# A change to a kernel

A Trainium2 kernel in raw Bass. Each change is traced through the code before it is run; then its result is given, and at the end why.

## The inputs

From the reference program:

~~~python
kernel_name = 'mk_lm_tower_d1_tok_ids768_r4_5d4cfe'
~~~

The reference program's inputs, by name, type and shape:

~~~text
x: int32 [16, 128]
mask_BS_i1_0: int32 [16, 128]
pos_BS: int32 [16, 128]
L0_tok_word_emb: float32 [30522, 192]
L0_tok_pos_emb: float32 [128, 192]
L0_tok_type_emb: float32 [2, 192]
L0_tok_gamma: float32 [192]
L0_tok_beta: float32 [192]
L0_attn_in_proj_weight: float32 [576, 192]
L0_attn_in_proj_bias: float32 [576]
L0_attn_logit_scale: float32 [12, 1, 1]
L0_attn_head_scale: float32 [12, 1, 1]
L0_attn_out_w: float32 [192, 192]
L0_attn_out_b: float32 [192]
L0_ffn_Wqk: float32 [192, 384]
L0_ffn_bqk: float32 [384]
L0_ffn_Wv: float32 [3, 192, 64]
L0_ffn_bv: float32 [3, 64]
L0_ffn_conv_w: float32 [64, 1, 3]
L0_ffn_conv_b: float32 [64]
L0_ffn_glob: float32 [4, 64]
L0_ffn_pos_bias: float32 [64, 64]
L0_ffn_Wg1: float32 [192, 32]
L0_ffn_bg1: float32 [32]
L0_ffn_Wg2: float32 [32, 3]
L0_ffn_bg2: float32 [3]
L0_ffn_Wp: float32 [192, 192]
L0_ffn_bp: float32 [192]
~~~

## The kernel

This version passes the check below. Parts that the changes do not touch are left out, as marked.

~~~python
from contextlib import ExitStack
import concourse.bass as bass
from concourse import mybir
ALU = mybir.AluOpType
ACT = mybir.ActivationFunctionType
AX = mybir.AxisListType
F32 = mybir.dt.float32
F32R = mybir.dt.float32r
F16 = mybir.dt.float16
BF16 = mybir.dt.bfloat16
I32 = mybir.dt.int32
U32 = mybir.dt.uint32
P = 128
# ... lines 14 to 17 left out
def block_kernel(nc, word_ids, type_ids, pos_ids, word_emb, pos_emb, type_emb, gamma, beta,
# ... lines 19 to 21 left out
    C = word_emb.shape[1]
    T = word_ids.shape[1]
    H = logit_scale.shape[0]
    D = C // H
    L = out.shape[0]
    NPOS = P // L
    E = b_g2.shape[0]
    HD = C // E
    G1 = b_g1.shape[0]
    CB = C - P
    NG = 3
    J = H // 2
    U = L // 2
    NQKV = 3 * C
# ... lines 36 to 39 left out
    NW2 = 3 * C + G1
# ... lines 41 to 46 stand in the diff
            return ctx.enter_context(nc.sbuf_tensor(name, shape, dt))
        def pb(name, shape, dt=F32):
            return ctx.enter_context(nc.psum_tensor(name, shape, dt))
        def sem(name):
            return ctx.enter_context(nc.semaphore(name))
        def two(name, shape, dt=F32):
# ... lines 53 to 67 stand in the diff
        ident_h = sb("ident_h", [P, P], F16)
        ident_b = sb("ident_b", [P, P], BF16)
        minus_half = sb("minus_half", [P, 2 * H])
        keep_in = sb("keep_in", [P, 4 * P], F16)
        eps = sb("eps", [P, 3])
        own_pos = sb("own_pos", [P, NPOS], F16)
# ... lines 74 to 80 stand in the diff
        wo_f = sb("wo_f", [P, 2, C])
        wo_s = sb("wo_s", [P, 2, C])
# ... lines 83 to 89 left out
        conv_c = sb("conv_c", [HD, 4])
        wg2_b = sb("wg2_b", [P, E, G1])
# ... lines 92 to 100 stand in the diff
        rs1 = two("rs1", [P, 1])
        nrg = two("nrg", [P, C])
        st2 = two("st2", [P, 6])
# ... lines 104 to 110 stand in the diff
        ssq = two("ssq", [P, 2 * H])
        ssc = two("ssc", [P, 2 * H])
        seed = two("seed", [P, 2 * H])
# ... lines 114 to 119 left out
        rnk = two("rnk", [P, 2 * H])
        unit = two("unit", [P, 2 * C])
        qks = two("qks", [P, 2 * H, 4 * D], F16)
# ... lines 123 to 139 stand in the diff
        LAST = 6
        LO = LAST + 2
        s_ids = sem("ids_loaded")
        s_tabs = sem("tables_loaded")
        s_zero = sem("weights_zeroed")
        s_win = sem("w_in_loaded")
# ... lines 146 to 148 left out
        s_pc = sem("pool_constants")
        s_id = sem("identities_copied")
        s_own = sem("own_positions_built")
# ... lines 152 to 167 stand in the diff
        s_ln2 = sem("rstd2_done")
        s_xn = sem("xn_done")
        s_nd = sem("stats2_dve")
# ... lines 171 to 177 stand in the diff
        s_rn = sem("rnorm_done")
# ... lines 179 to 181 left out
        s_unit = sem("unit_done")
# ... lines 183 to 189 stand in the diff
        s_mx = sem("max_done")
# ... lines 191 to 194 left out
        s_pv = sem("pv_done")
# ... lines 196 to 202 left out
        s_h1 = sem("h1_done")
# ... lines 204 to 211 left out
        p_xl = two("p_xl", [P, 2, 2 * P], F32R)
# ... lines 213 to 219 stand in the diff
        g_lg = sb("g_lg", [P, L * E])
# ... lines 221 to 238 left out
        p_ri = two("p_ri", [P, 2 * E])
# ... lines 240 to 246 stand in the diff
        q_xT = sem("p_x_transposed")
# ... lines 248 to 251 left out
        q_qe = sem("p_qk_copied")
# ... lines 253 to 275 left out
        pQ = [psT, psS]
# ... lines 277 to 283 left out
        def wait(eng, s, value):
            if not isinstance(value, int) or value > 0:
                eng.wait_ge(s, value)
        def steps(eng, stages, n, last, enter=None):
            for s in range(n + last):
                if enter and s == last + 2:
                    enter()
                stages(s, s % 2, lambda off: 0 <= s - off < n)
# ... lines 292 to 296 left out
        pvt = psD[:, 0:NG * P]
        pvo = pvt.rearrange("p (h x) -> p h x", x=SLOT)
# ... lines 299 to 312 stand in the diff
            hs16 = head_scale.rearrange("h a b -> h (a b)")
            sp.dma_start(hs_col[:, 0:1], hs16[0:P // D, :].unsqueeze(1).broadcast_to([P // D, D, 1])).then_inc(s_wop, 16)
            sp.dma_start(hs_col[0:CB, 1:2], hs16[P // D:H, :].unsqueeze(1).broadcast_to([H - P // D, D, 1])).then_inc(s_wop, 16)
            sp.dma_start(wp_f[:, 0, :], w_p[0:P, :]).then_inc(s_wop, 16)
            sp.dma_start(wp_f[0:CB, 1, :], w_p[P:C, :]).then_inc(s_wop, 16)
# ... lines 318 to 321 left out
            for e in range(E):
                dst = slice(2 * C + e * HD, 2 * C + (e + 1) * HD)
# ... lines 324 to 343 left out
            steps(sp, stages2, U, 2)
            for b in range(2):
# ... lines 346 to 374 stand in the diff
                pool.affine_select(out=mm_own[:, p, :], in_=mm_own[:, p, :], compare_op=ALU.is_ge, fill=0.0,
                                   base=L * r0, pattern=[[1, P]], channel_multiplier=-L).then_inc(s_mm, 1)
                wait(pool, s_mm, 4 * p)
                pool.affine_select(out=mm_sel[:], in_=mm_sel[:], compare_op=ALU.not_equal, fill=1.0,
                                   base=-64 * p, pattern=[[-1, J], [0, P]], channel_multiplier=1).then_inc(s_mm, 1)
                pool.wait_ge(s_mm, 4 * p + 1)
                pool.affine_select(out=mm_own[:, p, :], in_=mm_own[:, p, :], compare_op=ALU.is_ge, fill=0.0,
                                   base=L - 1 - L * r0, pattern=[[-1, P]], channel_multiplier=L).then_inc(s_mm, 1)
                pool.wait_ge(s_mm, 4 * p + 3)
                pool.affine_select(out=mm_own[:, p, :], in_=mm_own[:, p, :], compare_op=ALU.not_equal, fill=MASK_K,
                                   base=-(r0 + NPOS), pattern=[[0, P]], channel_multiplier=1).then_inc(s_mm, 1)
            def causal_mask():
                pool.affine_select(out=causal[:], in_=causal[:], compare_op=ALU.is_ge, fill=CAUSAL_OFF, base=0,
                                   pattern=[[0, 2], [-1, P]], channel_multiplier=1).then_inc(s_cz, 1)
# ... lines 389 to 396 left out
            def rnorm(t, b):
# ... lines 398 to 409 left out
                pool.tensor_tensor(nwt_q[:], nwt_y[:], qk_scale[:], ALU.mult).then_inc(s_nw, 1)
                wait(pool, s_nw, 8 * t + 5)
                pool.tensor_tensor(nwt_v[:], nwt_u[:], nwt_y[:], ALU.mult).then_inc(s_nw, 1)
                wait(pool, s_nw, 8 * t + 7)
                pool.tensor_scalar(nwt_w[:], nwt_v[:], -0.5, 1.5, ALU.mult, ALU.add).then_inc(s_nw, 1)
# ... lines 415 to 430 stand in the diff
                if on(1):
                    wait(pool, s_nd, 2 * s)
# ... lines 433 to 442 stand in the diff
                if isinstance(s, int) and s < LO:
                    if s == 0:
                        mask_rows(0)
# ... lines 446 to 453 stand in the diff
                    pool.wait_ge(q_kz, 1)
            steps(pool, stages, T, LAST)
# ... lines 456 to 470 left out
                    gate(s - 2, b)
# ... lines 472 to 482 stand in the diff
                act.wait_ge(s_w2, 16 * 17)
                act.activation(w2_hi[:], w2_f[:], ACT.Copy).then_inc(s_w2h, 1)
# ... lines 485 to 499 stand in the diff
                if isinstance(t, int) and t == 0:
                    act.wait_ge(s_sb, 1)
                act.activation(seed[b][:], ssc[b][:].bitcast(I32), ACT.Exp, bias=seed_bias[:, 0:1], scale=-HALF_LN2 / BITS).then_inc(s_sd, 1)
# ... lines 503 to 535 left out
            def stages(s, b, on):
# ... lines 537 to 557 left out
                if on(4):
# ... lines 559 to 565 stand in the diff
                    late_setup()
            steps(act, stages, T, LAST)
# ... lines 568 to 571 left out
            def p_qkcopy(u, b):
# ... lines 573 to 577 left out
                k01 = pQ[b][:, 0, 2 * P:4 * P].rearrange("p (a n) -> p a n", a=2)
                k2 = pQ[b][HD:P, 1, 0:2 * P]
                f = float(HD) ** -0.5
# ... lines 581 to 587 stand in the diff
                    r = slice(HD * e, HD * (e + 1))
                    act.activation(k[r, 0:2, P * e:P * (e + 1)], k01[r, :, :], ACT.Copy, scale=f).then_inc(q_qe, 1)
                for a in range(2):
                    r = slice(HD * a, HD * (a + 1))
                    act.activation(q2[r, :], pQ[b][0:HD, 1, P * a:P * (a + 1)], ACT.Copy).then_inc(q_qe, 1)
# ... lines 593 to 644 left out
                    p_ytcopy(s - 1, 1 - b)
# ... lines 646 to 652 stand in the diff
            dve.memset(hs_col[:], 1.0).then_inc(s_zero, 1)
            dve.memset(eps[:, 0:2], 1e-5)
            dve.memset(eps[:, 2:3], 1e-12)
# ... lines 656 to 662 stand in the diff
                dve.memset(qks[b][:].rearrange("p h x -> p (h x)").bitcast(U32), 0)
                dve.memset(nmx[b][:].bitcast(U32), 0)
            dve.memset(mm_own[:], MASK_K).then_inc(s_zero, 1)
# ... lines 666 to 681 stand in the diff
                        dve.tensor_scalar(qks[b][:, h0_:h0_ + H, 3 * D:3 * D + NPOS],
                                          own_pos[:].unsqueeze(1).broadcast_to([P, H, NPOS]), f, None, ALU.mult).then_inc(s_qm, 1)
                    dve.memset(qks[b][:, 0:H, 3 * D + NPOS:3 * D + NPOS + 1], -MASK_Q).then_inc(s_qm, 1)
                    dve.memset(qks[b][:, H:2 * H, 3 * D + NPOS:3 * D + NPOS + 1], MASK_K).then_inc(s_qm, 1)
                    for p in range(2):
                        o = 64 * p + J
# ... lines 688 to 705 stand in the diff
                dve.memset(qk_scale[:, H:2 * H], KEY_SCALE).then_inc(s_qsc, 1)
            def mask_sums():
                dve.wait_ge(s_mm, 8)
                dve.tensor_tensor(mm_sum[:], mm_own[:, 0, :], mm_own[:, 1, :], ALU.add).then_inc(s_mm, 1)
                dve.wait_ge(s_mm, 9)
                dve.tensor_tensor(mm_lhs[:], mm_sel[:], mm_sum[:].unsqueeze(1).broadcast_to([P, J, P]), ALU.add).then_inc(s_mm, 1)
            def late_setup():
                dve.wait_ge(s_wop, 16 * 8)
                for c in range(2):
                    dve.tensor_scalar(wo_s[:, c, :], wo_f[:, c, :], hs_col[:, c:c + 1], None, ALU.mult).then_inc(s_ws, 1)
# ... lines 716 to 741 stand in the diff
                dve.scalar_tensor_tensor(h0[:, bass.ds(t, 1), :].rearrange("p a c -> p (a c)"), nrg[b][:], rs1[b][:, 0:1], beta_b[:],
                                         ALU.mult, ALU.add).then_inc(s_aff, 1)
            def stats2(t, b):
                wait(dve, s_aff, 2 * t + 2)
                wait(dve, s_ln2, 2 * t - 2)
                dve.bn_stats(st2[b][:], h0[:, bass.ds(t, 1), :].rearrange("p a c -> p (a c)")).then_inc(s_nd, 1)
                wait(dve, s_nd, 2 * t + 1)
                dve.bn_aggr(mv2[b][:], st2[b][:]).then_inc(s_nd, 1)
# ... lines 750 to 756 stand in the diff
                dve.tensor_reduce(ssq[b][:], sq[b][:].rearrange("p (h d) -> p h d", d=D), AX.X, ALU.add).then_inc(s_ss, 1)
# ... lines 758 to 764 left out
            def maxima(t, b, g):
                wait(dve, s_sc, 3 * t + g + 1)
                wait(dve, s_mT, t - 1)
                dst = nmx[b][:].rearrange("q (p x) -> q p x", p=2)[:, :, 2 * g:2 * g + 2]
                dve.tensor_reduce(dst, psS[:, :, 0:2 * P].rearrange("q p (j c) -> q p j c", j=2), AX.X, ALU.max,
                                  negate=True).then_inc(s_mx, 1)
            def attn_out(t, b):
# ... lines 772 to 775 left out
                dve.tensor_tensor(oa[b][:, 0:C].rearrange("p (h d) -> p h d", d=D), pvo[:, :, 0:D],
                                  rsum[b][:].unsqueeze(2).broadcast_to([P, H, D]), ALU.mult).then_inc(s_oa, 1)
            def residual(t, b):
# ... lines 779 to 816 stand in the diff
                    if s == 3:
                        mask_sums()
# ... lines 819 to 825 stand in the diff
            def p_stats_end(u, b):
                for a in range(2):
                    if isinstance(u, int):
                        wait(dve, q_st, 4 * u + 1 + a)
                    dve.bn_aggr(p_mv[b][:, a, :], p_st[b][:, a, :]).then_inc(q_st, 1)
            def p_norm(u, b):
                wait(dve, q_rs, 2 * u + 2)
                wait(dve, q_xT, u - 1)
                for a in range(2):
                    dve.tensor_scalar(p_xn[b][:, a, 0:C], hb[:, bass.ds(2 * u + a, 1), :].rearrange("p a c -> p (a c)"), p_mv[b][:, a, 0:1],
                                      p_rs[b][:, a:a + 1], ALU.subtract, ALU.mult).then_inc(q_xn, 1)
            def p_lo(u, b):
                wait(dve, q_hi, u + 1)
# ... lines 839 to 845 stand in the diff
                wait(dve, q_cv, 2 * u + 1)
                dve.scalar_tensor_tensor(c[:, :, 0:P - 1], q0[:, :, 1:P], conv_c[:, 2:3], c[:, :, 0:P - 1], ALU.mult, ALU.add).then_inc(q_cv, 1)
            def p_logits(u, b):
                wait(dve, q_gp, u + 1)
                dve.tensor_reduce(g_lg[:, bass.ds(2 * E * u, 2 * E)], p_rw[b][:].rearrange("p a e g -> p (a e) g"), AX.X, ALU.add).then_inc(q_lg, 1)
# ... lines 851 to 955 left out
# ... lines 956 to 995 stand in the diff
# ... lines 996 to 998 left out
                for i in range(4):
                    h0_ = (i // 2) * H + 4 * g + 2 * (i % 2)
                    m = pe.transpose(trb[:, i * P:(i + 1) * P], qks[b][:, h0_:h0_ + 2, :].rearrange("p h x -> p (h x)"), ident_h[:])
                m.then_inc(s_tr, 1)
# ... lines 1003 to 1008 stand in the diff
                        m = pe.matmul(psS[:, p, j * P:(j + 1) * P], qkt[b][r, g, j, :], qkt[b][r, g, 2 + j, :], start=True, stop=True)
                m.then_inc(s_sc, 1)
            def max_transpose(t, b):
                wait(pe, s_mx, 3 * t + 3)
# ... lines 1013 to 1025 left out
                m.then_inc(s_st, 1)
# ... lines 1027 to 1037 stand in the diff
                wait(pe, s_pvc, t + 1)
# ... lines 1039 to 1041 left out
            def out_transpose(t, b):
                wait(pe, s_oa, t + 1)
                for c in range(2):
                    m = pe.transpose(psD[:, c * P:(c + 1) * P], oa[b][:, c * P:(c + 1) * P], ident[:])
# ... lines 1046 to 1108 stand in the diff
                    pe.wait_ge(s_h1, T)
# ... lines 1110 to 1204 left out
def kernel(**inputs):
# ... lines 1206 to 1212 left out
    def by_tile(ids):
        return ids.reshape(seqs, positions // near, near).transpose(1, 2, 0)
# ... lines 1215 to 1227 stand in the diff
    laid['b_qk'] = a['L0_ffn_bqk'][order]
    laid['w_g2'] = a['L0_ffn_Wg2'].T
    for name, key in (('w_v', 'Wv'), ('b_v', 'bv'), ('conv_w', 'conv_w'), ('conv_b', 'conv_b'), ('w_g1', 'Wg1'),
                      ('b_g1', 'bg1'), ('b_g2', 'bg2'), ('w_p', 'Wp'), ('b_p', 'bp')):
        laid[name] = a['L0_ffn_' + key]
# ... lines 1233 to 1243 left out
~~~

## The check

Each version is built for the chip and then run in the instruction-level simulator with its race detector on. The run must end, and the outputs must be finite and agree with the reference within bounds. A version can fail by a data race, a semaphore race, a deadlock, NaN or inf, wrong values, a read of memory that it has not written, or a refusal by the build. The simulator fills memory that was never written with NaN and refuses most reads of bytes that still belong to an earlier tile. The race detector takes semaphore waits and drains, with what follows from them, as order. Queue order serves between TensorE's matmuls and transposes, except in the row-tile case below; on another engine it does not order a compute instruction's write after an earlier compute instruction's read, whatever the distance. It also counts as data races, when nothing orders them, two engines on one PSUM bank and 32-partition quadrant, reads included; two matmuls from different row tiles of one tiling mode into one bank and quadrant; and two Pool instructions in which different Q7 cores both read or both write the same 16 partitions, the cores being counted from each operand's start partition. A wait on an engine's compute instruction covers its earlier compute instructions. Most reads of SBUF or PSUM bytes last written under another tensor's name are refused, padding included.

## Change 1, to the kernel above

~~~diff
--- before.py
+++ after.py
@@ -41,6 +41,8 @@
     DA = D + 1
     SLOT = 32
     HG = H // NG
+    QV = NQKV // 2
+    NV = 6
     ctx = ExitStack()
     with ctx:
         def sb(name, shape, dt=F32):
@@ -53,15 +55,14 @@
             return [sb(f"{name}{i}", shape, dt) for i in range(2)]
         ids_w = sb("ids_w", [P, T], I32)
         ids_t = sb("ids_t", [P, T], I32)
-        type_f = sb("type_f", [P, T])
-        pos_row_i = sb("pos_row_i", [P, T * P], I32)
-        iota_p = sb("iota_p", [P, 1])
+        ids_p = sb("ids_p", [P, T], I32)
+        ids_c = sb("ids_c", [P, T], I32)
+        pos_0 = sb("pos_0", [P, C])
+        type_0 = sb("type_0", [P, C])
         pos_tab = sb("pos_tab", [P, C])
         type_tab = sb("type_tab", [P, 2, C])
-        type_diff = sb("type_diff", [P, C])
-        pos_tab0 = sb("pos_tab0", [P, C])
-        pos_parts = sb("pos_parts", [P, 3, C], BF16)
-        pos_rest = sb("pos_rest", [P, 1, C])
+        pos_type = sb("pos_type", [P, 2, C])
+        pos_type_d = nc.dram_tensor("pos_type_d", (2 * P, C), F32, kind="Internal").ap()
         gamma_b = sb("gamma_b", [P, C])
         beta_b = sb("beta_b", [P, C])
         ident = sb("ident", [P, P])
@@ -74,7 +75,9 @@
         lscale = sb("lscale", [P, H])
         lscale_min = sb("lscale_min", [P, H])
         qk_scale = sb("qk_scale", [P, 2 * H])
-        wi_f = sb("wi_f", [P, 2, NQKV])
+        wi_f = sb("wi_f", [P, 2, QV])
+        wi_r = sb("wi_r", [P, QV])
+        wl_f = sb("wl_f", [P, 2, QV])
         w2_f = sb("w2_f", [P, 2, NW2])
         w2_hi = sb("w2_hi", [P, 2, NW2], F32R)
         w2_lo = sb("w2_lo", [P, 2, NW2], F32R)
@@ -92,9 +95,6 @@
         bg2_b = sb("bg2_b", [P, E])
         word = sb("word", [P, T, C])
         h0 = sb("h0", [P, T, C])
-        onehot = two("onehot", [P, P], BF16)
-        emb_a = two("emb_a", [P, C])
-        emb_b = two("emb_b", [P, C])
         st1 = two("st1", [P, 6])
         mv1 = two("mv1", [P, 2])
         ve1 = two("ve1", [P, 1])
@@ -104,7 +104,7 @@
         mv2 = two("mv2", [P, 2])
         ve2 = two("ve2", [P, 1])
         rs2 = two("rs2", [P, 1])
-        xn = two("xn", [P, 2 * P])
+        xn = two("xn", [P, C])
         xt = two("xt", [P, 2, P])
         qkf = two("qkf", [P, 2 * C])
         sq = two("sq", [P, 2 * C])
@@ -123,17 +123,17 @@
         qkt = two("qkt", [P, NG, 4, P], F16)
         nmx = two("nmx", [P, P], F16)
         nmt = two("nmt", [P, P], F16)
-        vnew = two("vnew", [P, C])
-        vaug = two("vaug", [P, H, SLOT])
+        vaug = [sb(f"vaug{i}", [P, H, SLOT]) for i in range(NV)]
         et = two("et", [P, J, 2, P])
         pvs = two("pvs", [P, NG * P])
         rsum = two("rsum", [P, H])
         oa = two("oa", [P, 2 * P])
         ot = two("ot", [P, 2, P])
         h1t = two("h1t", [P, C])
-        psA = pb("psA", [P, 512])
+        psAC = pb("psAC", [P, 2, 512])
+        psA = psAC[:, 0, :]
+        psC = psAC[:, 1, :]
         psB = pb("psB", [P, 512])
-        psC = pb("psC", [P, 512])
         psD = pb("psD", [P, 512])
         psS = pb("psS", [P, 2, 512])
         psT = pb("psT", [P, 2, 512])
@@ -152,16 +152,19 @@
         s_qm = sem("mask_columns_built")
         s_qsc = sem("logit_scales")
         s_tb = sem("tables_added")
-        s_pp = sem("position_parts")
+        s_wc = sem("w_in_centred")
         s_one = sem("ones_columns")
         s_mm = sem("mask_rows_built")
         s_cz = sem("causal_built")
         s_ws = sem("w_out_scaled")
         s_w2h = sem("w2_high")
         s_w2l = sem("w2_low")
-        s_word = [sem(f"word_rows_{i}") for i in range(LO + 1)]
-        s_oh = sem("onehot_built")
-        s_pos = sem("pos_rows_out")
+        s_idx = sem("other_ids_loaded")
+        s_cix = sem("table_index")
+        s_ptd = sem("position_type_table_stored")
+        s_row0 = sem("first_tile_rows")
+        s_word = [sem(f"word_rows_{i}") for i in range(T)]
+        s_pt = [sem(f"position_type_rows_{i}") for i in range(T)]
         s_e1 = sem("embed_dve")
         s_ln1 = sem("rstd1_done")
         s_aff = sem("affine_done")
@@ -171,7 +174,6 @@
         s_qc = sem("qk_copied")
         s_xT = sem("x_transposed")
         s_xc = sem("x_t_copied")
-        s_qk = sem("qk_done")
         s_qkv = sem("qkv_done")
         s_sq = sem("squares_done")
         s_ss = sem("square_sums")
@@ -183,7 +185,6 @@
         s_uh = sem("unit_hi")
         s_ul = sem("unit_lo")
         s_v = sem("v_copied")
-        s_va = sem("v_augmented")
         s_tr = sem("qk_transposed")
         s_qkt = sem("qkt_copied")
         s_sc = sem("scores_done")
@@ -213,7 +214,7 @@
         q_all = sb("q_all", [P, U, 2 * P])
         q2_all = sb("q2_all", [P, U, P])
         k_bd = sb("k_bd", [P, U, 3, 2 * P])
-        q0_raw = [pos_row_i[0:HD, 2 * P * i:2 * P * (i + 1)].bitcast(F32) for i in range(2)]
+        q0_raw = two("q0_raw", [HD, 2 * P])
         v_all = word[:].rearrange("p t c -> p (t c)").rearrange("p (k d) -> p k d", d=HD)
         p_rl = two("p_rl", [P, 2, G1])
         p_rw = two("p_rw", [P, 2, E, G1])
@@ -240,7 +241,7 @@
         p_fc = two("p_fc", [P, 2 * E])
         p_sum = two("p_sum", [P, 2 * E])
         p_yt = two("p_yt", [P, 2, 2 * P])
-        p_o = [x[:].rearrange("p (a n) -> p a n", a=2) for x in qkf]
+        p_o = [x[:].rearrange("p (a n) -> p a n", a=2) for x in sq]
         q_st = sem("p_stats")
         q_rs = sem("p_rstd")
         q_xn = sem("p_xn_done")
@@ -299,14 +300,16 @@
         @block.sync
         def _(sp):
             sp.dma_start(ids_w[:], word_ids).then_inc(s_ids, 16)
-            sp.dma_start(pos_row_i[:], pos_ids.partition_broadcast(P)).then_inc(s_tabs, 16)
+            sp.dma_start(ids_p[:], pos_ids).then_inc(s_idx, 16)
             sp.dma_start(type_tab[:].rearrange("p a c -> p (a c)"),
                          type_emb.rearrange("a c -> (a c)").partition_broadcast(P)).then_inc(s_tabs, 16)
-            sp.dma_start(wi_f[:, 0, :], w_in[0:P, :]).then_inc(s_win, 16)
-            sp.wait_ge(s_zero, 1)
-            sp.dma_start(wi_f[0:CB, 1, :], w_in[P:C, :]).then_inc(s_win, 16)
-            sp.dma_start(wi_f[CB:CB + 1, 1, :], b_in.unsqueeze(0)).then_inc(s_win, 16)
-            sp.wait_ge(s_zero, 3)
+            sp.dma_start(wi_f[:].rearrange("p a n -> p (a n)"), w_in[0:P, :]).then_inc(s_win, 16)
+            for p in range(2):
+                half = slice(p * QV, (p + 1) * QV)
+                sp.dma_start(wi_r[p * CB:(p + 1) * CB - 1, :], w_in[P:C - 1, half]).then_inc(s_win, 16)
+                sp.dma_start(wi_r[(p + 1) * CB - 1:(p + 1) * CB, :], b_in[half].unsqueeze(0)).then_inc(s_win, 16)
+            sp.dma_start(wl_f[:].rearrange("p a n -> p (a n)"), w_in[C - 1, :].partition_broadcast(P)).then_inc(s_win, 16)
+            sp.wait_ge(s_zero, 2)
             sp.dma_start(wo_f[:, 0, :], w_out[0:P, :]).then_inc(s_wop, 16)
             sp.dma_start(wo_f[0:CB, 1, :], w_out[P:C, :]).then_inc(s_wop, 16)
             sp.dma_start(wo_f[CB:CB + 1, 1, :], b_out.unsqueeze(0)).then_inc(s_wop, 16)
@@ -346,29 +349,42 @@
                 sp.wait_ge(s_out[b], 16 * (U // 2))
         @block.gpsimd
         def _(pool):
-            pool.iota(iota_p[:], pattern=[[0, 1]], base=0, channel_multiplier=1,
-                      allow_small_or_imprecise_dtypes=True).then_inc(s_pc, 1)
             pool.memset(ident[:], 0.0).then_inc(s_pc, 1)
-            pool.wait_ge(s_pc, 2)
+            pool.wait_ge(s_pc, 1)
             pool.affine_select(out=ident[:], in_=ident[:], compare_op=ALU.not_equal, fill=1.0, base=0,
                                pattern=[[-1, P]], channel_multiplier=1).then_inc(s_pc, 1)
+            def rows_of(dst, table, ids, t, done):
+                pool.indirect_dma_start(dst, None, table, bass.IndirectOffsetOnAxis(ids[:, t:t + 1].bitcast(U32), 0)).then_inc(done, 16)
+            def gather(t):
+                rows_of(word[:, t, :], word_emb, ids_w, t, s_word[t])
+            def gather_pt(t):
+                if t == 1:
+                    pool.wait_ge(s_cix, 1)
+                    pool.wait_ge(s_ptd, 16)
+                pool.wait_ge(s_word[t], 16)
+                pool.indirect_dma_start(word[:, t, :], None, pos_type_d,
+                                        bass.IndirectOffsetOnAxis(ids_c[:, t:t + 1].bitcast(U32), 0),
+                                        compute_op=ALU.add).then_inc(s_pt[t], 16)
             pool.wait_ge(s_ids, 16)
-            def gather(t):
-                pool.indirect_dma_start(
-                    word[:, t, :], None, word_emb,
-                    bass.IndirectOffsetOnAxis(ids_w[:, t:t + 1].bitcast(U32), 0)).then_inc(s_word[min(t, LO)], 16)
-            for t in range(2):
+            gather(0)
+            pool.wait_ge(s_idx, 32)
+            rows_of(pos_0[:], pos_emb, ids_p, 0, s_pt[0])
+            rows_of(type_0[:], type_emb, ids_t, 0, s_pt[0])
+            for t in range(1, 3):
                 gather(t)
             pool.memset(own_pos[:], 1.0).then_inc(s_pc, 1)
-            pool.wait_ge(s_pc, 4)
+            pool.wait_ge(s_pc, 3)
             pool.affine_select(out=own_pos[:], in_=own_pos[:], compare_op=ALU.is_ge, fill=0.0, base=0,
                                pattern=[[-L, NPOS]], channel_multiplier=1).then_inc(s_pc, 1)
-            pool.wait_ge(s_pc, 5)
+            pool.wait_ge(s_pc, 4)
             pool.affine_select(out=own_pos[:], in_=own_pos[:], compare_op=ALU.is_ge, fill=0.0, base=L - 1,
                                pattern=[[L, NPOS]], channel_multiplier=-1).then_inc(s_own, 1)
-            for t in range(2, 8):
+            for t in range(3, 6):
                 gather(t)
-            LATER_WORDS = ((8,), (9, 10), (), (11, 12), (13,), (14,), (15,), ())
+            gather_pt(1)
+            gather_pt(2)
+            LATER_WORDS = ((6, 7), (8, 9), (10, 11), (12, 13), (14, 15))
+            LATER_ROWS = ((3,), (4,), (5,), (6,), (7,), (8,), (9,), (10,), (11,), (12,), (13,), (14,), (15,))
             def mask_rows(p):
                 pool.wait_ge(s_zero, 6)
                 r0 = 64 * p + J
@@ -415,16 +431,12 @@
                 wait(pool, s_nw, 8 * t + 8)
                 wait(pool, s_unit, t - 1)
                 pool.tensor_tensor(rnk[b][:], nwt_w[:], nwt_q[:], ALU.mult).then_inc(s_rn, 1)
-            def augment_v(t, b):
-                wait(pool, s_v, t + 1)
-                wait(pool, s_pv, 3 * (t - 1))
-                pool.tensor_copy(vaug[b][:, :, 0:D], vnew[b][:].rearrange("p (h d) -> p h d", d=D)).then_inc(s_va, 1)
             def unit_lo(t, b):
                 wait(pool, s_uh, 2 * t + 2)
                 u = unit[b][:].rearrange("p (h d) -> p h d", d=D)
                 pool.tensor_tensor(qks[b][:, 0:H, D:2 * D], u[:, 0:H, :], qks[b][:, 0:H, 0:D], ALU.subtract).then_inc(s_ul, 1)
                 pool.tensor_tensor(qks[b][:, H:2 * H, 2 * D:3 * D], u[:, H:2 * H, :], qks[b][:, H:2 * H, 0:D], ALU.subtract).then_inc(s_ul, 1)
-            pool.wait_ge(s_zero, 4)
+            pool.wait_ge(s_zero, 3)
             def stages(s, b, on):
                 if on(2):
                     squares(s - 2, b)
@@ -433,10 +445,8 @@
                     rstd(ve2[1 - b], rs2[1 - b], mv2[1 - b], eps[:, 0:1], s_ln2, s - 1)
                 if on(2):
                     rnorm(s - 2, b)
-                if on(3):
-                    augment_v(s - 3, 1 - b)
-                if on(0):
-                    wait(pool, s_e1, 4 * s + 4)
+                if on(0):
+                    wait(pool, s_e1, 2 * s + 2)
                     rstd(ve1[b], rs1[b], mv1[b], eps[:, 2:3], s_ln1, s)
                 if on(3):
                     unit_lo(s - 3, 1 - b)
@@ -446,8 +456,12 @@
                         causal_mask()
                     if s == 1:
                         mask_rows(1)
+                if s < len(LATER_WORDS):
                     for t in LATER_WORDS[s]:
                         gather(t)
+                if s < len(LATER_ROWS):
+                    for t in LATER_ROWS[s]:
+                        gather_pt(t)
                 if isinstance(s, int) and s == T + 2:
                     pool.wait_ge(s_ul, 2 * T)
                     pool.memset(k_bd[:], 0.0).then_inc(q_kz, 1)
@@ -472,11 +486,13 @@
             steps(pool, stages2, U, 3)
         @block.scalar
         def _(act):
+            act.dma_start(ids_t[:], type_ids).then_inc(s_idx, 16)
             act.dma_start(pos_tab[:], pos_emb).then_inc(s_tabs, 16)
-            act.dma_start(ids_t[:], type_ids).then_inc(s_tabs, 16)
             act.dma_start(gamma_b[:], gamma.partition_broadcast(P)).then_inc(s_misc, 16)
             act.dma_start(beta_b[:], beta.partition_broadcast(P)).then_inc(s_misc, 16)
             act.dma_start(lscale[:], logit_scale.rearrange("h a b -> (h a b)").partition_broadcast(P)).then_inc(s_misc, 16)
+            act.wait_ge(s_tb, 1)
+            act.dma_start(pos_type_d.rearrange("(a p) c -> p a c", a=2), pos_type[:]).then_inc(s_ptd, 16)
             act.wait_ge(s_qsc, 1)
             act.activation(qk_scale[:, 0:H], lscale_min[:], ACT.Exp).then_inc(s_qsc, 1)
             def late_setup():
@@ -485,15 +501,15 @@
             def copy_xt(t, b):
                 wait(act, s_xT, t + 1)
                 wait(act, s_qkv, t - 1)
-                act.activation(xt[b][:].rearrange("p a n -> p (a n)"), psA[:, 2 * P:4 * P], ACT.Copy).then_inc(s_xc, 1)
+                act.activation(xt[b][:], psAC[:, :, QV:QV + P], ACT.Copy).then_inc(s_xc, 1)
             def copy_qk(t, b):
-                wait(act, s_qk, t + 1)
+                wait(act, s_qkv, t + 1)
                 wait(act, s_unit, t - 1)
-                act.activation(qkf[b][:], psC[:, 0:2 * C], ACT.Copy).then_inc(s_qc, 1)
-            def copy_v(t, b):
-                wait(act, s_qkv, t + 1)
-                wait(act, s_va, t - 1)
-                act.activation(vnew[b][:], psA[:, 0:C], ACT.Copy).then_inc(s_v, 1)
+                act.activation(qkf[b][:].rearrange("p (a n) -> p a n", a=2), psAC[:, :, 0:C], ACT.Copy).then_inc(s_qc, 1)
+            def copy_v(t, i):
+                wait(act, s_pv, 3 * (t - NV + 1))
+                v = vaug[i][:].rearrange("p (a h) x -> p a h x", a=2)[:, :, :, 0:D]
+                act.activation(v, psAC[:, :, C:QV].rearrange("p a (h d) -> p a h d", d=D), ACT.Copy).then_inc(s_v, 1)
             def seed_norms(t, b):
                 wait(act, s_ss, 2 * t + 2)
                 wait(act, s_rn, t - 1)
@@ -559,7 +575,7 @@
                     copy_max(s - 4, b)
                 if on(1):
                     copy_qk(s - 1, 1 - b)
-                    copy_v(s - 1, 1 - b)
+                    copy_v(s - 1, (s - 1) % NV)
                 if on(5):
                     copy_ot(s - 5, 1 - b)
                 if isinstance(s, int) and s == LAST:
@@ -581,7 +597,7 @@
                 if isinstance(u, int) and u == 0:
                     act.wait_ge(q_kz, 1)
                 wait(act, q_cv, 2 * (u - 1))
-                act.activation(q0_raw[b], pQ[b][0:HD, 0, 0:2 * P], ACT.Copy).then_inc(q_qe, 1)
+                act.activation(q0_raw[b][:], pQ[b][0:HD, 0, 0:2 * P], ACT.Copy).then_inc(q_qe, 1)
                 act.activation(q[0:HD, :], pQ[b][0:HD, 0, 0:2 * P], ACT.Identity, bias=conv_c[:, 3:4], scale=conv_c[:, 1:2]).then_inc(q_qe, 1)
                 act.activation(q[HD:P, :], pQ[b][HD:P, 0, 0:2 * P], ACT.Copy).then_inc(q_qe, 1)
                 for e in range(2):
@@ -646,7 +662,6 @@
             unrolled(stages3, U, 2)
         @block.vector
         def _(dve):
-            dve.memset(wi_f[:, 1, :], 0.0).then_inc(s_zero, 1)
             dve.memset(w2_f[:, 1, :], 0.0).then_inc(s_zero, 1)
             dve.memset(wo_f[:, 1, :], 0.0)
             dve.memset(wp_f[:, 1, :], 0.0)
@@ -656,7 +671,7 @@
             dve.memset(minus_half[:], -0.5).then_inc(s_zero, 1)
             dve.memset(seed_bias[:], HALF_LN2 * (127.0 - MID)).then_inc(s_sb, 1)
             dve.memset(keep_in[:], 1.0).then_inc(s_id, 1)
-            dve.wait_ge(s_pc, 3)
+            dve.wait_ge(s_pc, 2)
             dve.tensor_copy(ident_h[:], ident[:]).then_inc(s_id, 1)
             dve.tensor_copy(ident_b[:], ident[:]).then_inc(s_id, 1)
             for b in range(2):
@@ -666,16 +681,29 @@
             dve.memset(mm_sel[:], 0.0).then_inc(s_zero, 1)
             dve.memset(causal[:], 0.0).then_inc(s_zero, 1)
             for b in range(2):
-                for tile in (xn[b], oa[b]):
-                    dve.memset(tile[:, C:C + 1], 1.0)
-                    dve.memset(tile[:, C + 1:2 * P], 0.0)
+                dve.memset(xn[b][:, C - 1:C], 1.0)
+                dve.memset(oa[b][:, C:C + 1], 1.0)
+                dve.memset(oa[b][:, C + 1:2 * P], 0.0)
                 dve.memset(p_xn[b][:, :, C:C + 1], 1.0)
                 dve.memset(p_xn[b][:, :, C + 1:2 * P], 0.0)
-                dve.memset(p_yt[b][HD:HD + 1, 1, :], 1.0)
-                dve.memset(vaug[b][:, :, D:DA], 1.0)
-                dve.memset(vaug[b][:, :, DA:SLOT], 0.0).then_inc(s_one, 1)
+                dve.memset(p_yt[b][HD:HD + 1, 1, :], 1.0).then_inc(s_one, 1)
+            for i in range(NV):
+                dve.memset(vaug[i][:, :, D:DA], 1.0)
+                dve.memset(vaug[i][:, :, DA:SLOT], 0.0).then_inc(s_one, 1)
+            def tables():
+                dve.wait_ge(s_idx, 32)
+                dve.scalar_tensor_tensor(ids_c[:], ids_t[:], float(P), ids_p[:], ALU.mult, ALU.add).then_inc(s_cix, 1)
+                dve.wait_ge(s_tabs, 32)
+                dve.tensor_tensor(pos_type[:], type_tab[:], pos_tab[:].unsqueeze(1).broadcast_to([P, 2, C]), ALU.add).then_inc(s_tb, 1)
+            def centre_w():
+                dve.wait_ge(s_win, 16 * 6)
+                dve.tensor_tensor(wi_f[:], wi_f[:], wl_f[:], ALU.subtract).then_inc(s_wc, 1)
+                for p in range(2):
+                    rows = slice(p * CB, (p + 1) * CB - 1)
+                    dve.tensor_tensor(wi_r[rows, :], wi_r[rows, :], wl_f[rows, p, :], ALU.subtract).then_inc(s_wc, 1)
+            tables()
             dve.wait_ge(s_own, 1)
-            dve.wait_ge(s_zero, 7)
+            dve.wait_ge(s_zero, 6)
             def mask_columns():
                 for b in range(2):
                     for h0_, f in ((0, MASK_Q), (H, MASK_K)):
@@ -688,18 +716,7 @@
                         dve.tensor_scalar(nmx[b][:, o:o + NPOS], own_pos[:], MASK_Q, None, ALU.mult).then_inc(s_qm, 1)
                         dve.memset(nmx[b][:, o + NPOS:o + NPOS + 1], -MASK_Q).then_inc(s_qm, 1)
             mask_columns()
-            dve.wait_ge(s_tabs, 64)
-            dve.tensor_tensor(type_diff[:], type_tab[:, 1, :], type_tab[:, 0, :], ALU.subtract).then_inc(s_tb, 1)
-            dve.tensor_tensor(pos_tab0[:], pos_tab[:], type_tab[:, 0, :], ALU.add).then_inc(s_tb, 1)
-            dve.tensor_copy(type_f[:], ids_t[:]).then_inc(s_tb, 1)
-            dve.wait_ge(s_tb, 2)
-            dve.tensor_copy(pos_parts[:, 0, :], pos_tab0[:]).then_inc(s_pp, 1)
-            dve.wait_ge(s_pp, 1)
-            dve.tensor_tensor(pos_rest[:, 0, :], pos_tab0[:], pos_parts[:, 0, :], ALU.subtract).then_inc(s_pp, 1)
-            dve.wait_ge(s_pp, 2)
-            dve.tensor_copy(pos_parts[:, 1, :], pos_rest[:, 0, :]).then_inc(s_pp, 1)
-            dve.wait_ge(s_pp, 3)
-            dve.tensor_tensor(pos_parts[:, 2, :], pos_rest[:, 0, :], pos_parts[:, 1, :], ALU.subtract).then_inc(s_pp, 1)
+            centre_w()
             def early_setup():
                 dve.wait_ge(s_misc, 16 * 3)
                 dve.tensor_scalar(lscale_min[:], lscale[:], LOG_SCALE_MAX, None, ALU.min).then_inc(s_qsc, 1)
@@ -716,26 +733,22 @@
             def w2_setup():
                 dve.wait_ge(s_w2h, 1)
                 dve.tensor_tensor(w2_lo[:], w2_f[:], w2_hi[:].bitcast(F32), ALU.subtract).then_inc(s_w2l, 1)
-            def build_onehot(t, b):
-                wait(dve, s_pos, t - 1)
-                dve.tensor_scalar(onehot[b][:], pos_row_i[:, bass.ts(t, P)], iota_p[:, 0:1], None, ALU.is_equal).then_inc(s_oh, 1)
-            def embed(t, b):
-                if isinstance(t, int) and t < LO:
-                    dve.wait_ge(s_word[t], 16)
-                dve.scalar_tensor_tensor(emb_a[b][:], type_diff[:], type_f[:, bass.ds(t, 1)],
-                                         word[:, bass.ds(t, 1), :].rearrange("p a c -> p (a c)"), ALU.mult, ALU.add).then_inc(s_e1, 1)
-            def embed_rows(t, b):
-                wait(dve, s_e1, 4 * t + 1)
-                wait(dve, s_pos, t + 1)
-                dve.tensor_tensor(emb_b[b][:], emb_a[b][:], psA[:, 0:C], ALU.add).then_inc(s_e1, 1)
+            def first_rows():
+                dve.wait_ge(s_word[0], 16)
+                dve.wait_ge(s_pt[0], 32)
+                dve.tensor_tensor(word[:, 0, :], word[:, 0, :], pos_0[:], ALU.add).then_inc(s_row0, 1)
+                dve.wait_ge(s_row0, 1)
+                dve.tensor_tensor(word[:, 0, :], word[:, 0, :], type_0[:], ALU.add).then_inc(s_row0, 1)
+                dve.wait_ge(s_row0, 2)
             def embed_stats(t, b):
-                wait(dve, s_e1, 4 * t + 2)
-                dve.bn_stats(st1[b][:], emb_b[b][:]).then_inc(s_e1, 1)
-                wait(dve, s_e1, 4 * t + 3)
+                if t > 0:
+                    dve.wait_ge(s_pt[t], 16)
+                dve.bn_stats(st1[b][:], word[:, t, :]).then_inc(s_e1, 1)
+                wait(dve, s_e1, 2 * t + 1)
                 dve.bn_aggr(mv1[b][:], st1[b][:]).then_inc(s_e1, 1)
             def centre(t, b):
-                wait(dve, s_e1, 4 * t + 4)
-                dve.scalar_tensor_tensor(nrg[b][:], emb_b[b][:], mv1[b][:, 0:1], gamma_b[:], ALU.subtract, ALU.mult).then_inc(s_aff, 1)
+                wait(dve, s_e1, 2 * t + 2)
+                dve.scalar_tensor_tensor(nrg[b][:], word[:, t, :], mv1[b][:, 0:1], gamma_b[:], ALU.subtract, ALU.mult).then_inc(s_aff, 1)
             def normalise(t, b):
                 wait(dve, s_ln1, 2 * t + 2)
                 wait(dve, s_aff, 2 * t + 1)
@@ -750,7 +763,7 @@
             def normalise2(t, b):
                 wait(dve, s_ln2, 2 * t + 2)
                 wait(dve, s_xT, t - 1)
-                dve.tensor_scalar(xn[b][:, 0:C], h0[:, bass.ds(t, 1), :].rearrange("p a c -> p (a c)"), mv2[b][:, 0:1], rs2[b][:, 0:1],
+                dve.tensor_scalar(xn[b][:, 0:C - 1], h0[:, t, 0:C - 1], mv2[b][:, 0:1], rs2[b][:, 0:1],
                                   ALU.subtract, ALU.mult).then_inc(s_xn, 1)
             def square_sums(t, b):
                 wait(dve, s_sq, t + 1)
@@ -779,38 +792,33 @@
                 wait(dve, s_pr, t + 1)
                 if not isinstance(t, int) or t >= 2:
                     wait(dve, s_st1[b], (t - b) * 8)
-                dve.tensor_tensor(h1t[b][:], psA[:, 0:C], h0[:, bass.ds(t, 1), :].rearrange("p a c -> p (a c)"), ALU.add).then_inc(s_h1, 1)
-            dve.wait_ge(s_pc, 1)
+                dve.tensor_tensor(h1t[b][:], psS[:, 0, 2 * P:2 * P + C], h0[:, bass.ds(t, 1), :].rearrange("p a c -> p (a c)"), ALU.add).then_inc(s_h1, 1)
             dve.wait_ge(s_misc, 16 * 3)
             def stages(s, b, on):
-                if on(0):
-                    build_onehot(s, b)
-                    embed(s, b)
+                if s == 0:
+                    first_rows()
+                if on(1):
+                    normalise2(s - 1, 1 - b)
                 if on(3):
                     units(s - 3, 1 - b)
-                if on(6):
-                    residual(s - 6, b)
                 if on(2):
                     square_sums(s - 2, b)
                 if on(4):
                     maxima(s - 4, b, 0)
                 if on(0):
-                    embed_rows(s, b)
-                if on(1):
-                    normalise2(s - 1, 1 - b)
+                    embed_stats(s, b)
                 if on(4):
                     maxima(s - 4, b, 1)
                 if on(0):
-                    embed_stats(s, b)
+                    centre(s, b)
+                    normalise(s, b)
+                    stats2(s, b)
                 if on(4):
                     maxima(s - 4, b, 2)
-                if on(0):
-                    centre(s, b)
-                    normalise(s, b)
                 if on(5):
                     attn_out(s - 5, 1 - b)
-                if on(0):
-                    stats2(s, b)
+                if on(6):
+                    residual(s - 6, b)
                 if isinstance(s, int):
                     if s == 0:
                         early_setup()
@@ -819,7 +827,7 @@
                         late_setup()
                     if s == T + 1:
                         w2_setup()
-            steps(dve, stages, T, LAST, lambda: dve.wait_ge(s_word[LO], 16 * (T - LO)))
+            steps(dve, stages, T, LAST)
             def p_stats(u, b):
                 for a in range(2):
                     dve.bn_stats(p_st[b][:, a, :], hb[:, bass.ds(2 * u + a, 1), :].rearrange("p a c -> p (a c)")).then_inc(q_st, 1)
@@ -839,7 +847,7 @@
                 dve.tensor_tensor(p_xl[b][:].rearrange("p a n -> p (a n)"), pX[b][:],
                                   p_xh[b][:].bitcast(F32).rearrange("p a n -> p (a n)"), ALU.subtract).then_inc(q_lo, 1)
             def p_conv(u, b):
-                q0 = q0_raw[b].rearrange("p (a n) -> p a n", a=2)
+                q0 = q0_raw[b][:].rearrange("p (a n) -> p a n", a=2)
                 c = q_all[0:HD, bass.ds(u, 1), :].rearrange("p o (a n) -> p (o a) n", a=2)
                 wait(dve, q_qe, 9 * u + 2)
                 dve.scalar_tensor_tensor(c[:, :, 1:P], q0[:, :, 0:P - 1], conv_c[:, 0:1], c[:, :, 1:P], ALU.mult, ALU.add).then_inc(q_cv, 1)
@@ -956,40 +964,31 @@
             unrolled(stages3, U, 2)
         @block.tensor
         def _(pe):
-            WARM_END = {4: 10, 5: 0}
             def keep_warm(bank, n, width=P):
                 for _ in range(n):
                     pe.matmul(bank[:, 0:width], ident_h[:], keep_in[:, 0:width], start=True, stop=True)
-            pe.wait_ge(s_pc, 3)
+            pe.wait_ge(s_pc, 2)
             pe.wait_ge(s_id, 3)
             keep_warm(psT[:, 0, :], 60)
-            pe.wait_ge(s_pp, 4)
-            def pos_rows(t, b):
-                wait(pe, s_oh, t + 1)
-                wait(pe, s_h1, t - 5)
-                wait(pe, s_v, t - 1)
-                for k in range(3):
-                    m = pe.matmul(psA[:, 0:C], onehot[b][:], pos_parts[:, k, :], start=(k == 0), stop=(k == 2))
-                m.then_inc(s_pos, 1)
             def x_transpose(t, b):
                 wait(pe, s_xn, t + 1)
-                wait(pe, s_e1, 4 * (t + 1) + 2 if not isinstance(t, int) else 4 * min(t + 1, T - 1) + 2)
-                wait(pe, s_h1, t - 4)
-                for c in range(2):
-                    m = pe.transpose(psA[:, (c + 2) * P:(c + 3) * P], xn[b][:, c * P:(c + 1) * P], ident[:])
+                wait(pe, s_v, t)
+                if t == 0:
+                    pe.wait_ge(s_one, 2)
+                pe.transpose(psA[:, QV:QV + P], xn[b][:, 0:P], ident[:])
+                m = pe.transpose(psC[:, QV:QV + P], xn[b][:, P:C].unsqueeze(1).broadcast_to([P, 2, CB]), ident[:])
                 m.then_inc(s_xT, 1)
-            def qk_product(t, b):
+            def qkv_wide(t, b):
                 wait(pe, s_xc, t + 1)
-                wait(pe, s_qc, t)
-                if isinstance(t, int) and t == 0:
-                    pe.wait_ge(s_win, 48)
-                    pe.wait_ge(s_one, 2)
-                for c in range(2):
-                    m = pe.matmul(psC[:, 0:2 * C], xt[b][:, c, :], wi_f[:, c, 0:2 * C], start=(c == 0), stop=(c == 1))
-                m.then_inc(s_qk, 1)
-            def v_product(t, b):
-                for c in range(2):
-                    m = pe.matmul(psA[:, 0:C], xt[b][:, c, :], wi_f[:, c, 2 * C:3 * C], start=(c == 0), stop=(c == 1))
+                wait(pe, s_v, t)
+                if t == 0:
+                    pe.wait_ge(s_wc, 3)
+                for p in range(2):
+                    pe.matmul(psAC[:, p, 0:QV], xt[b][:, 0, :], wi_f[:, p, :], start=True, stop=False, skip_group_check=True)
+            def qkv_narrow(t, b):
+                for p in range(2):
+                    r = slice(64 * p, 64 * p + 64)
+                    m = pe.matmul(psAC[:, p, 0:QV], xt[b][r, 1, :], wi_r[r, :], start=False, stop=True, skip_group_check=True)
                 m.then_inc(s_qkv, 1)
             def transposes(t, b, g):
                 wait(pe, s_ul, 2 * t + 2)
@@ -1003,6 +1002,8 @@
             def scores(t, b, g):
                 wait(pe, s_qkt, 3 * t + g + 1)
                 wait(pe, s_mx, 3 * t + g)
+                if g == 0:
+                    wait(pe, s_h1, t - 2)
                 for j in range(2):
                     for p in range(2):
                         r = slice(64 * p, 64 * p + 64)
@@ -1027,11 +1028,13 @@
             def weighted(t, b, g):
                 wait(pe, s_ex, 3 * t + g + 1)
                 if g == 0:
-                    wait(pe, s_va, t + 1)
+                    wait(pe, s_v, t + 1)
+                if t + g == 0:
+                    pe.wait_ge(s_one, 2 + NV)
                 for j in range(2):
                     for p in range(2):
                         i = 2 * j + p
-                        m = pe.matmul(pvt[SLOT * i:SLOT * (i + 1), g * P:(g + 1) * P], vaug[b][:, HG * g + i, :],
+                        m = pe.matmul(pvt[SLOT * i:SLOT * (i + 1), g * P:(g + 1) * P], vaug[t % NV][:, HG * g + i, :],
                                       et[b][:, 2 * g + j, p, :], start=True, stop=True)
                 m.then_inc(s_pv, 1)
             def back_transpose(t, b):
@@ -1046,63 +1049,56 @@
                 m.then_inc(s_oT, 1)
             def project(t, b):
                 wait(pe, s_ot, t + 1)
-                wait(pe, s_v, t + 5 if not isinstance(t, int) else min(t + 5, T))
+                wait(pe, s_mx, min(3 * (t + 3), 3 * T))
                 if isinstance(t, int) and t == 0:
                     pe.wait_ge(s_ws, 2)
                 for c in range(2):
-                    m = pe.matmul(psA[:, 0:C], ot[b][:, c, :], wo_s[:, c, :], start=(c == 0), stop=(c == 1))
+                    m = pe.matmul(psS[:, 0, 2 * P:2 * P + C], ot[b][:, c, :], wo_s[:, c, :], start=(c == 0), stop=(c == 1))
                 m.then_inc(s_pr, 1)
             def stages(s, b, on):
                 if on(5):
                     scores_t(s - 5, 1 - b, 0)
                 if on(4):
                     transposes(s - 4, b, 0)
-                if on(6):
-                    project(s - 6, b)
                 if on(5):
                     scores_t(s - 5, 1 - b, 1)
                     weighted(s - 5, 1 - b, 0)
                 if on(4):
                     scores(s - 4, b, 0)
+                if on(1):
+                    x_transpose(s - 1, 1 - b)
+                if on(4):
                     transposes(s - 4, b, 1)
-                if on(0):
-                    pos_rows(s, b)
+                if 0 < s < 5:
+                    keep_warm(psT[:, 0, :], 14)
                 if on(5):
                     scores_t(s - 5, 1 - b, 2)
                     weighted(s - 5, 1 - b, 1)
                 if on(4):
                     scores(s - 4, b, 1)
                     transposes(s - 4, b, 2)
-                if isinstance(s, int) and 0 < s < 5:
-                    keep_warm(psT[:, 0, :], 14)
-                if on(1):
-                    x_transpose(s - 1, 1 - b)
+                if on(1):
+                    qkv_wide(s - 1, 1 - b)
+                if on(4):
+                    scores(s - 4, b, 2)
                 if on(5):
                     weighted(s - 5, 1 - b, 2)
-                if on(4):
-                    scores(s - 4, b, 2)
-                if isinstance(s, int) and 0 < s < 5:
+                if on(1):
+                    qkv_narrow(s - 1, 1 - b)
+                if 0 < s < 5 or s > T:
                     keep_warm(psT[:, 0, :], 14)
-                if on(1):
-                    qk_product(s - 1, 1 - b)
-                elif isinstance(s, int) and s > T:
-                    wait(pe, s_qc, T)
-                    keep_warm(psC, 12)
                 if on(4):
                     max_transpose(s - 4, b)
                 if on(5):
                     back_transpose(s - 5, 1 - b)
-                if on(1):
-                    v_product(s - 1, 1 - b)
-                if isinstance(s, int) and s in WARM_END:
-                    wait(pe, s_qc, s)
-                    keep_warm(psC, WARM_END[s])
-                if isinstance(s, int) and s > T:
-                    keep_warm(psC, 6)
+                if on(6):
+                    project(s - 6, b)
+                if s == 4 or s > T:
+                    keep_warm(psT[:, 0, :], 10)
                 if on(5):
                     out_transpose(s - 5, 1 - b)
             steps(pe, stages, T, LAST)
-            keep_warm(psC, 30, 4 * P)
+            keep_warm(psT[:, 0, :], 30, 4 * P)
             def p_xT(u, b):
                 wait(pe, q_xn, 2 * u + 2)
                 if isinstance(u, int) and u == 0:
@@ -1215,13 +1211,17 @@
     laid = {
         'word_ids': by_tile(a['x']).reshape(-1, 128).T,
         'type_ids': by_tile(a['mask_BS_i1_0']).reshape(-1, 128).T,
-        'pos_ids': by_tile(a['pos_BS']).reshape(-1),
+        'pos_ids': by_tile(a['pos_BS']).reshape(-1, 128).T,
         'word_emb': a['L0_tok_word_emb'], 'pos_emb': a['L0_tok_pos_emb'], 'type_emb': a['L0_tok_type_emb'],
         'gamma': a['L0_tok_gamma'], 'beta': a['L0_tok_beta'],
         'w_in': a['L0_attn_in_proj_weight'].T, 'b_in': a['L0_attn_in_proj_bias'],
         'logit_scale': a['L0_attn_logit_scale'], 'head_scale': a['L0_attn_head_scale'],
         'w_out': a['L0_attn_out_w'].T, 'b_out': a['L0_attn_out_b'],
     }
+    c = a['L0_tok_word_emb'].shape[1]
+    apart = _np.concatenate([_np.arange(c), _np.arange(2 * c, 5 * c // 2), _np.arange(c, 2 * c), _np.arange(5 * c // 2, 3 * c)])
+    laid['w_in'] = laid['w_in'][:, apart]
+    laid['b_in'] = laid['b_in'][apart]
     hd = a['L0_ffn_Wqk'].shape[1] // 6
     order = _np.concatenate([_np.arange(hd) + hd * e for e in (0, 1, 3, 4, 2, 5)])
     laid['w_qk'] = a['L0_ffn_Wqk'][:, order]
~~~

### Trace

1. The hunks in order.
 - Constants `QV = NQKV // 2`, `NV = 6`.
 - Tables and ids: `pos_row_i`, `iota_p`, `onehot`, `emb_*`, `pos_parts` go. `ids_p`, `ids_c`, `pos_0`, `type_0`, `pos_type` and the DRAM table `pos_type_d` come.
 - Weights: `wi_f` becomes [P,2,QV], with `wi_r` and `wl_f` new. `xn` shrinks to C columns.
 - `vnew` goes; `vaug` gets six slots. `psA` and `psC` become halves of `psAC`.
 - Semaphores: `s_wc`, `s_idx`, `s_cix`, `s_ptd`, `s_row0`, `s_pt[]` in; `s_pp`, `s_oh`, `s_pos`, `s_qk`, `s_va` out. `s_zero` and `s_pc` lose one increment each.
 - `q0_raw` gets its own buffer; `p_o` moves to `sq`.
 - SP, Pool and ACT: new loads, accumulate gathers, table store, `copy_xt`/`copy_qk`/`copy_v`.
 - DVE: `tables`, `centre_w`, `first_rows`, reordered stages; `residual` reads `psS[:, 0, 2P:2P+C]` and runs last.
 - PE: `x_transpose`, `qkv_wide`, `qkv_narrow`; `project` writes psS bank 0; warm matmuls move to psT.
 - Host: permuted `w_in` and `b_in`.

2. Sizes. `LATER_WORDS` ends at 15, so T = 16. `xn[b][:, P:C]` is broadcast to [P,2,CB] and fills P columns, so CB = 64, C = 192, QV = 288. Columns 288 to 415 and 256 to 447 each stay inside a 512-column bank. PSUM stays at 2+1+1+2+2 = 8 banks.

3. Counts. `s_zero`: w2_f 1, hs_col 2, minus_half 3, mm_own 4, mm_sel 5, causal 6. The printed waits are 2, 3, 6, 6; all are reachable and cover their memsets. `s_pc`: ident 1 and 2, own_pos 3 and 4; waits 1, 2, 3, 4 fit. `s_win` has 1 + 4 + 1 = 6 DMAs and the wait is 96. `s_one` is 2 + 6 = 8, matching `2 + NV`. Closed.

4. Does the embedding table reach its readers? `ids_c` is type*128 + pos; the store puts `pos_type[p, a]` in row a*128 + p. The store follows `act.wait_ge(s_tb, 1)`. `gather_pt(1)` waits `s_cix` and `s_ptd` 16, and each `gather_pt` waits `s_word[t]` 16 before accumulating. The DMA page of the Trainium skill allows accumulation on the GpSimd queue, and warns that nothing holds the bytes against another access; the full-count waits answer that. Row 15 is issued at stage 12 and read at stage 15 after `dve.wait_ge(s_pt[t], 16)`. Tile 0 is added by DVE with `s_row0` between the adds. Closed.

5. Is the projection arithmetic right? Normalised rows sum to zero, so subtracting the last weight row from the others replaces column C-1, which then holds 1.0 against the bias row. `wi_r` holds rows 128 to 190 and the bias for half 0 in partitions 0-63 and for half 1 in 64-127. The repeated transpose gives both halves of `xt[:,1,:]` the same 64 rows. The host order makes each half QK part then V part. `start=True` in `qkv_wide` and `start=False` in `qkv_narrow` form one group per bank, with no write to psAC between. The two narrow row tiles write different banks. Closed for values. Whether the builder takes a stride-0 stationary operand is not settled by the printed lines.

6. psAC reuse. `x_transpose(t)` waits `s_v >= t`, after the ACT reads of tile t-1. `qkv_wide` waits `s_xc`. `copy_v` follows `copy_qk`, which waits `s_qkv >= t + 1`. The `vaug` slot t%6 was last read by tile t-6; the wait `s_pv >= 3*(t-5)` covers it. Closed. The place of `copy_xt` among ACT's stages is left out, so a cycle with the earlier `qkv_wide` cannot be ruled on.

7. Warm matmuls on psT. For s > T they follow `weighted(s-5, ., 2)` (in stage 21, that of stage 20), which waits for all three exponentials of that tile. At stage 4 no printed score product has reached psT yet. No printed conflict.

8. psS bank 0, middle trips. `project(t)` runs in PE stage t+6. Against `maxima`: it waits `min(3 * (t + 3), 3 * T)`, so tile t+2 is fully reduced. Against scores: `scores(t', ., 0)` waits `s_h1 >= t' - 2`, so the residuals through t'-3 have read the bank. Against the preceding residual: take t = 10. In the same PE stage 16, `scores(12, ., 0)` waits `s_h1 >= 10`, so `residual(9)` is finished before `project(10)`. Closed while scores exist, which means t + 2 <= 15, t <= 13.

9. The tail: what orders `residual(13)` before `project(14)`? PE stage 20 has no scores, since tile 16 does not exist. The last `s_h1` wait in the loop was in `scores(15, ., 0)`, for 13, covering residuals 0 to 12.
 - `wait(pe, s_mx, min(51, 48))` names `maxima(15, ., 2)` in DVE stage 19. DVE stage 19 then runs `attn_out(14)` and afterwards `residual(13)`, so the maxima do not cover it.
 - `wait(pe, s_ot, 15)` goes back to `out_transpose(14)`, whose wait is `s_oa >= 15`, raised by `attn_out(14)`. That also precedes `residual(13)`.
 - Apart from 14 warm matmuls, which hold no wait, the earlier PE work of stage 20 is tile 15's `scores_t`, `weighted` and `back_transpose`. The printed waits are on exponentials, V and `s_pvc`, none raised by the residual.

10. Before the change `residual(s - 6, b)` stood ahead of `attn_out(s - 5, ...)`. The chain `s_oa` to `s_ot` to `project` then covered the previous residual. Moving `residual` behind `attn_out` removes that cover; the new `s_h1` wait in `scores` replaces it only through t = 13.

11. The same with t = 15, stage 21: `s_ot >= 16` leads to `attn_out(15)` in DVE stage 20, before `residual(14)`; `s_mx` stays at 48. `project(15)` writes `psS[:, 0, 256:448]`, the columns `residual(14)` reads. `pe.wait_ge(s_h1, T)` comes only in the later phase.

12. Is it a hazard on the chip? The PSUM page of the Trainium skill says a TensorE write and a VectorE read of one bank and quadrant at once raise PSUM_COLLISION and spoil data; here the bytes coincide too. Between two engines the detector counts order only from waits and drains, with what follows from them, so the 24 warm matmuls between are no cover.

13. Remaining: `mv2`, `nrg` and `st1` reuse on DVE is covered by the `s_aff` and `s_e1` waits, since a wait covers earlier instructions. `p_o` on `sq` is written after DVE's `q_st` waits, which cover the square sums.

14. Weighing: the unordered pair `residual(13)`/`project(14)`, repeated for 14/15, follows from printed waits on every schedule. The broadcast transpose and the unseen ACT order are only possibilities. The forecast is a data race in psS bank 0 in the drain stages.

Verdict before the run: it fails with a data race (chance of passing: 12 in 100).

### Result

The version was refused by the build.

~~~text
AssertionError: matmul: the stationary operand (lhsT) lowers to [[192, 128], [0, 2], [1, 64]], which must be a [K, M] pattern with exactly one free dimension (got 3 dims including the partition dim); slice or rearrange lhsT so its free dims merge (the compiler back end: "RHS AP can only have one free dimension")
  line 1100, in _: steps(pe, stages, T, LAST)
  line 292, in steps: stages(s, s % 2, lambda off: 0 <= s - off < n)
  line 1069, in stages: x_transpose(s - 1, 1 - b)
  line 979, in x_transpose: m = pe.transpose(psC[:, QV:QV + P], xn[b][:, P:C].unsqueeze(1).broadcast_to([P, 2, CB]), ident[:])
~~~

## Trying a fix

The message refuses the stationary operand of the second transpose in `x_transpose`. Its pattern `[[192, 128], [0, 2], [1, 64]]` is `xn[b][:, P:C]` after `broadcast_to([P, 2, CB])`: 128 partitions of a 192-element row, then a repeat of step 0, count 2, and 64 columns. A step of 0 does not merge with the unit step, so two free dimensions remain where one is allowed. That broadcast came with the change. `qkv_narrow` needs both partition halves, so the repeat must lie in memory: `C + CB` is 256, exactly `2 * P` columns. Writing it on DVE leaves one full transpose. The build stopped before the race of steps 9 to 11 could show: `project(14)` and `project(15)` lack a wait for the preceding residual, which `s_h1 >= t` supplies.

~~~diff
--- before.py
+++ after.py
@@ -105,5 +105,5 @@
         ve2 = two("ve2", [P, 1])
         rs2 = two("rs2", [P, 1])
-        xn = two("xn", [P, C])
+        xn = two("xn", [P, 2 * P])
         xt = two("xt", [P, 2, P])
         qkf = two("qkf", [P, 2 * C])
@@ -683,4 +683,5 @@
             for b in range(2):
                 dve.memset(xn[b][:, C - 1:C], 1.0)
+                dve.memset(xn[b][:, 2 * P - 1:2 * P], 1.0)
                 dve.memset(oa[b][:, C:C + 1], 1.0)
                 dve.memset(oa[b][:, C + 1:2 * P], 0.0)
@@ -764,4 +765,6 @@
                 wait(dve, s_ln2, 2 * t + 2)
                 wait(dve, s_xT, t - 1)
+                dve.tensor_scalar(xn[b][:, C:2 * P - 1], h0[:, t, P:C - 1], mv2[b][:, 0:1], rs2[b][:, 0:1],
+                                  ALU.subtract, ALU.mult)
                 dve.tensor_scalar(xn[b][:, 0:C - 1], h0[:, t, 0:C - 1], mv2[b][:, 0:1], rs2[b][:, 0:1],
                                   ALU.subtract, ALU.mult).then_inc(s_xn, 1)
@@ -977,5 +980,5 @@
                     pe.wait_ge(s_one, 2)
                 pe.transpose(psA[:, QV:QV + P], xn[b][:, 0:P], ident[:])
-                m = pe.transpose(psC[:, QV:QV + P], xn[b][:, P:C].unsqueeze(1).broadcast_to([P, 2, CB]), ident[:])
+                m = pe.transpose(psC[:, QV:QV + P], xn[b][:, P:2 * P], ident[:])
                 m.then_inc(s_xT, 1)
             def qkv_wide(t, b):
@@ -1051,4 +1054,5 @@
                 wait(pe, s_ot, t + 1)
                 wait(pe, s_mx, min(3 * (t + 3), 3 * T))
+                wait(pe, s_h1, t)
                 if isinstance(t, int) and t == 0:
                     pe.wait_ge(s_ws, 2)
~~~

The second transpose now reads 128 contiguous columns, all written: 63 repeated values and the 1.0 at column 255. `s_xn` still rises once per tile, on the later instruction, so its wait covers both. The width returns to 256, 512 bytes more per partition. `residual(t-1)` needs only `project(t-1)` and earlier stages, so the new `s_h1` wait should close no cycle. The left-out ACT order and bank uses remain the main risk. Chance of passing: 68 in 100.

The patched version passed the check.

The pass confirms that the stored repeat builds and agrees with the reference; it was not run on a chip. The patch cures the operand, at the price of the narrower `xn` and of one more VectorE instruction per tile. "must lie in memory" is too strong: two transposes of `xn[b][:, P:C]`, into the two partition halves of `psC`, might serve, untested. The `s_h1` wait repeats that of `scores` through t = 13; no run tested it alone.

## Why change 1 failed

The rule comes from the message: outside the DoubleRow modes, a stationary operand must have exactly one free dimension once it is lowered, and in `pe.transpose` the data is that operand. Two free dimensions with counts above 1 merge only when the outer step equals inner count times inner step, here 64; the outer step is 0. Before the change `x_transpose` read plain slices `xn[b][:, c * P:(c + 1) * P]` of a `2 * P` wide tile, one run each.

On a chip. The build refuses this version, so no program exists and nothing reaches a chip.

The trace in hindsight. Step 5 reached the place and left it: "Whether the builder takes a stride-0 stationary operand is not settled by the printed lines". Step 14 then kept it as a possibility. Writing the operand as step and count pairs would have shown two free dimensions that cannot merge. A refusal by the build also comes before any race, so step 14's ranking put the later stage first.

The race of steps 9 to 11 was never run by itself. A recount supports it: `residual(13)` follows `attn_out(14)` in DVE stage 19, and the printed waits before `project(14)` (`s_ot` at 15, `s_mx` at 48) do not reach it, while the last printed loop wait on `s_h1` is for 13. Step 14's "on every schedule" claims more than this shows, since parts of the ScalarE code and of the TensorE code before `project(14)` are left out and could hold an ordering wait. It is a likely second fault of this version, and the patched version closes it with `wait(pe, s_h1, t)`. The counts in steps 2, 3 and 8 hold.

To carry over. When a change feeds a broadcast or rearranged view to a TensorE transpose or matmul as the stationary operand, write out its step and count pairs and check that the free dimensions merge into one. Settle that before ranking races, since a refused operand stops the build first.
